# A change to a kernel

A Trainium2 kernel in raw Bass. Each change is traced through the code before it is run; then its result is given, and at the end why.

## The inputs

The reference program's inputs, by name, type and shape:

~~~text
x: float32 [8, 128, 512]
ctx_4096: float32 [8, 128, 512]
mask_BxSxS2_bk0: bool [8, 128, 128]
L0_xattn_position_bias: float32 [32, 128, 128]
L0_xattn_ln_weight: float32 [512]
L0_xattn_w_q: float32 [4096, 512]
L0_xattn_w_k: float32 [4096, 512]
L0_xattn_w_v: float32 [4096, 512]
L0_xattn_w_out: float32 [512, 4096]
L0_ffn_weight: float32 [512, 512]
L0_ffn_bias: float32 [512]
L0_ffn_gate_w: float32 [8, 512]
L0_ffn_in_channel_scale: float32 [8, 512]
L0_ffn_out_channel_scale: float32 [8, 512]
~~~

## The kernel

This version passes the check below. Parts that the changes do not touch are left out, as marked.

~~~python
from contextlib import ExitStack
import concourse.bass as bass
from concourse import mybir
F32 = mybir.dt.float32
F32R = mybir.dt.float32r
BF16 = mybir.dt.bfloat16
ALU = mybir.AluOpType
ACT = mybir.ActivationFunctionType
AX = mybir.AxisListType
P = 128
B = 8
D = 512
DC = D // P
NH = 32
HALF = B // 2
HT = HALF * P
VG = D // P
NG = NH // VG
NPAIR = NH // 2
NVG = NG // 2
E = 8
EPS = 1e-5
STACK = 64
# ... lines 24 to 28 left out
SLOT = {1: 0, 6: 1, 2: 2, 5: 3, 7: 4, 4: 5, 3: 6}
PART = {1: 0, 6: 1, 2: 1, 5: 2, 7: 2, 4: 3, 3: 3}
PARTS = (slice(0, 1), slice(1, 3), slice(3, 5), slice(5, 7))
# ... lines 32 to 35 left out
VALUES = [("V", g, t) for g in range(NVG) for t in range(HALF)]
KEYS = [("K", p) for p in range(NPAIR)]
QUERIES = [("Q", p) for p in range(NPAIR)]
def groups():
    order = KEYS[0:2]
    for g in range(NVG):
        k = 2 + 3 * g
        order = order + VALUES[4 * g:4 * g + 2] + KEYS[k:k + 1] + VALUES[4 * g + 2:4 * g + 4] + KEYS[k + 1:k + 3]
    return order + KEYS[14:] + QUERIES
# ... lines 45 to 51 stand in the diff
    def put(cycle, slot, *found):
        beside.setdefault((cycle, slot), []).extend(found)
    def weights_at(m):
        return at[KEYS[m]] if m < NPAIR else at[QUERIES[m - NPAIR]]
    for m in range(NPAIR + 2):
        k = weights_at(m)
        near = m > 0 and weights_at(m - 1) == k - 1
        if m:
            put(k, 4 if near else 1, ("WX", m + 1, 0))
        put(k, 6 if near else 5, ("WX", m + 1, 1))
        put(k + 1, 1, ("WX", m + 1, 2))
        if m <= NPAIR:
            put(k + 1, 0, ("WL", m + 2, 0))
        put(k + 1, 2, ("WX", m + 1, 3))
        if m <= NPAIR:
            put(k + 1, 2, ("WL", m + 2, 1))
# ... lines 68 to 130 left out
    def product(n, i):
        return [("P", n, i), (READ[i], n)] + ([("SAVE", n, READ[i])] if n < NKV and READ[i] in RESULT else [])
    steps = [("WARM",), ("WS", 0), *[("WX", 0, part) for part in range(4)], ("WL", 1, 0), ("WL", 1, 1), ("VL", 0), ("WS", 1),
             ("CX", 1), ("CX", 2), *product(0, 1), ("CT", "T3"), ("CT", "T1"), ("CX", 7), ("WX", 1, 0), *product(0, 2),
             *product(1, 1), ("CT", "T2"), ("CX", 6), ("P", 0, 7), ("CX", 5), *product(0, 6), ("CT", "T4"), ("CX", 3), ("CX", 4),
             *product(0, 5), *product(0, 7)[1:]]
    for k in range(at[QUERIES[1]] + 1):
# ... lines 138 to 144 left out
        for slot in range(7):
            if slot in new:
                steps += product(k, new[slot])
            if slot in old:
                steps += product(k - 1, old[slot])
            steps += beside.get((k, slot), [])
    def slot(j, early, middle, late, extra=()):
# ... lines 152 to 200 stand in the diff
    group_at = {group: n for n, group in enumerate(GROUPS)}
    def count(*kinds):
        found = [step for step in steps if step[0] in kinds]
        assert len(set(found)) == len(found)
        return {step: n + 1 for n, step in enumerate(found)}
    nth_product = {step[1:]: n for step, n in count("P").items()}
    assert len(nth_product) == 7 * len(GROUPS)
    nth_act_read = count("E1", "C11")
    nth_dve_read = count("E6", "E65", "C22", "C12", "C21")
    nth_out = {step[1:]: n for step, n in count("OUT").items()}
    nth_split = {step[1:]: n for step, n in count("WX").items()}
# ... lines 212 to 216 left out
    unit_at = {unit: j for j, unit in enumerate(UNITS)}
    with ExitStack() as ctx:
# ... lines 219 to 227 left out
        w_stage = sb("w_stage", [P, 8, 2 * P], F32)
        w_hi, w_lo = sb("w_hi", [P, 7, 2 * P], F32R), sb("w_lo", [P, 7, 2 * P], F32R)
        ring = sb("ring", [P, 3, 4, 512], F32)
        mask_neg = sb("mask_neg", [P, B, P], BF16)
        bias_raw = sb("bias_raw", [P, 2, P], F32)
# ... lines 233 to 240 left out
        logit_neg_max = sb("logit_neg_max", [P, B], F32)
# ... lines 242 to 248 left out
        x_hi, x_lo = sb("x_hi", [P, 7, 2, 512], F32R), sb("x_lo", [P, 7, 2, 512], F32R)
        k_first, v_first = sb("k_first", [P, 2, B * P], F32), sb("v_first", [P, B, 2 * P], F32)
        probs, probs_t = sb("probs", [P, 2, HALF, P], F32), sb("probs_t", [P, 2, HALF * P], F32)
        k_second, v_second = sb("k_second", [P, 2, B * P], F32), sb("v_second", [P, B, 2 * P], F32)
        o_hi, o_lo = sb("o_hi", [P, 2, B * P], F32R), sb("o_lo", [P, 2, B * P], F32R)
        wo_raw = sb("wo_raw", [P, 2, D], F32)
        wo_hi, wo_lo = sb("wo_hi", [P, 2, D], F32R), sb("wo_lo", [P, 2, D], F32R)
        ffn_bias_bc = sb("ffn_bias_bc", [P, D], F32)
        scales_raw = sb("scales_raw", [STACK, 2, D], F32)
        routing = sb("routing", [P, B, STACK], F32)
        gate_sb, exps = sb("gate_sb", [P, DC, E], F32), sb("exps", [P, B, E], F32)
        gap = sb("gap", [P, 12 * 256 - 3 * D - B * STACK - DC * E - B * E], F32)
        bias_mask = sb("bias_mask", [P, 2, HALF, P], F32)
        acc = sb("acc", [P, B, D], F32)
        k_tiles, v_tiles = [k_first, k_second], [v_first, v_second]
# ... lines 264 to 266 left out
        mask_words = early[:, 6, 0:B * P // 4].bitcast(mybir.dt.uint32)
        mask_u8 = early[:, 6, 0:B * P // 4].bitcast(mybir.dt.uint8).rearrange("p (b k) -> p b k", k=P)
        scaled_hi = x_hi[:, 0:4].rearrange("p b c t -> p b (c t)")
        scaled_lo = x_lo[:, 0:4].rearrange("p b c t -> p b (c t)")
        sign_w = x_hi[:, 4:6].rearrange("p b c t -> p (b c) t")
# ... lines 272 to 288 stand in the diff
        d_x, d_lnw, d_mask = [sem(f"d_x{n}") for n in range(4)], sem("d_lnw"), sem("d_mask")
        d_acc = sem("d_acc")
        d_k, d_v = [sem("d_k0"), sem("d_k1")], [sem("d_v0"), sem("d_v1")]
        d_bias, d_wo = [sem("d_bias0"), sem("d_bias1")], sem("d_wo")
        d_ffn_w, d_ffn_small, d_out = sem("d_ffn_w"), sem("d_ffn_small"), sem("d_out")
        pe_warm, pe_prod, pe_x, pe_s, pe_t = [sem(n) for n in ("pe_warm", "pe_prod", "pe_x", "pe_s", "pe_t")]
        pe_pv, pe_out, pe_nt, pe_gate, pe_rt = [sem(n) for n in ("pe_pv", "pe_out", "pe_nt", "pe_gate", "pe_rt")]
# ... lines 296 to 298 left out
        a_wo_hi = sem("a_wo_hi")
        a_nt, a_rexp, a_rt, a_os, a_yhi = sem("a_nt"), sem("a_rexp"), sem("a_rt"), sem("a_os"), sem("a_yhi")
# ... lines 301 to 303 left out
        v_chain, v_var, v_ms, v_sign = sem("v_chain"), sem("v_var"), sem("v_ms"), sem("v_sign")
        v_fvar, v_n, v_rmax, v_routing = sem("v_fvar"), sem("v_n"), sem("v_rmax"), sem("v_routing")
        v_y, v_ylo, v_prod, v_stats = sem("v_y"), sem("v_ylo"), sem("v_prod"), sem("v_stats")
        v_scales, v_last_res = sem("v_scales"), sem("v_last_res")
        v_vsum, v_vs4, v_xsum, v_res, v_start = sem("v_vsum"), sem("v_vs4"), sem("v_xsum"), sem("v_res"), sem("v_start")
        g_zero, g_ident, g_bm, g_wsum, g_wlo = sem("g_zero"), sem("g_ident"), sem("g_bm"), sem("g_wsum"), sem("g_wlo")
        g_wo_lo, g_xb, g_res, g_clear = sem("g_wo_lo"), sem("g_xb"), sem("g_res"), sem("g_clear")
# ... lines 311 to 316 stand in the diff
                    parts[step[0]](*step[1:])
        def banks_of(n):
            if n >= NKV + 2:
                return proj_bank
            return (proj_bank, out_bank, s_bank)[(n - NKV) % 3]
# ... lines 322 to 325 left out
        def weights_of(n):
            kind, *index = GROUPS[n]
            return index[0] + (NPAIR if kind == "Q" else 0)
        def group_with(m):
            return group_at[("K", m) if m < NPAIR else ("Q", m - NPAIR)]
        def low_done(m, part):
            if m < ON_POOL:
                return v_wlo, nth_split[m, part]
            return g_wlo, nth_split[m, part] - 4 * ON_POOL
# ... lines 335 to 344 left out
        def last_score(p):
            return max(unit_at[2 * p + k, half] for k in range(2) for half in range(2)) + 1
# ... lines 347 to 354 left out
        def _(sp):
            def pair_weights(m, row):
                w = wk if m < NPAIR else wq
                h = 2 * (m % NPAIR)
                if m and row == 0:
                    sp.wait_ge(*low_done(m - 1, 0))
                    sp.wait_ge(*low_done(m - 1, 1))
                    sp.wait_ge(g_wsum, 4 * m)
                elif m:
                    sp.wait_ge(*low_done(m - 1, 2))
                    sp.wait_ge(*low_done(m - 1, 3))
# ... lines 366 to 380 left out
            def save(n, name):
# ... lines 382 to 387 left out
                else:
                    pair, b = 2 * (2 * index[0] + i), j * HALF + index[1]
# ... lines 390 to 393 left out
            def mask_load():
# ... lines 395 to 397 left out
                sp.dma_start(lnw_bc, ln_w.rearrange("(a n) -> a n", a=1).to_broadcast([P, D])).then_inc(d_lnw, 16)
            def x_load(i):
                if i >= HALF:
                    sp.wait_ge(v_hs, i - HALF + 1)
                sp.dma_start(x_tiles[:, i % HALF], x[i]).then_inc(d_x[i % HALF], 16)
            def keys_and_values(p):
                if p >= NPAIR:
                    return
                saved(group_at["K", p])
                for t in range(HALF):
# ... lines 408 to 411 left out
                elif p == 1:
                    sp.wait_ge(pe_prod, max(last_of(n) for n in range(NKV)))
                else:
                    sp.wait_ge(pe_s, last_score(p - 2))
                sp.dma_start(k_tiles[p % 2][:], k_spill[p]).then_inc(d_k[p % 2], 16)
# ... lines 417 to 426 stand in the diff
                else:
                    sp.wait_ge(g_wo_lo, p)
                sp.dma_start(wo_raw[:], wo[p]).then_inc(d_wo, 16)
            def residual_load():
                sp.wait_ge(pe_x, B)
                for tiles in halves:
                    sp.dma_start(acc[:, tiles], x[tiles].rearrange("b t n -> t b n")).then_inc(d_acc, 16)
            def small_loads():
                sp.wait_ge(g_clear, 1)
                sp.dma_start(ffn_bias_bc[:], ffn_bias.rearrange("(a n) -> a n", a=1).to_broadcast([P, D])).then_inc(d_ffn_small, 16)
# ... lines 437 to 447 stand in the diff
                else:
# ... lines 449 to 455 stand in the diff
            pool.memset(ident[:], 0.0).then_inc(g_zero, 1)
            pool.wait_ge(g_zero, 1)
            pool.affine_select(out=ident[:], in_=ident[:], compare_op=ALU.not_equal, fill=1.0, base=0,
                               pattern=[[-1, P]], channel_multiplier=1).then_inc(g_ident, 1)
            def pair_sums(m):
                for row in range(2):
                    pool.wait_ge(d_w[row], 16 * (m + 1))
                pool.tensor_tensor(w_stage[:, 4], w_stage[:, 0], w_stage[:, 5], ALU.subtract).then_inc(g_wsum, 1)
                pool.wait_ge(g_wsum, 4 * m + 1)
                pool.tensor_tensor(w_stage[:, 1], w_stage[:, 6], w_stage[:, 4], ALU.subtract).then_inc(g_wsum, 1)
                pool.tensor_tensor(w_stage[:, 3], w_stage[:, 5], w_stage[:, 6], ALU.add).then_inc(g_wsum, 1)
                pool.wait_ge(g_wsum, 4 * m + 2)
                pool.tensor_tensor(w_stage[:, 7], w_stage[:, 2], w_stage[:, 1], ALU.subtract).then_inc(g_wsum, 1)
            def query_weights_low(m, part):
                if m < ON_POOL:
                    return
                hi, lo = split_tiles(m, part)
# ... lines 473 to 490 stand in the diff
                pool.memset(routing[:], 0.0).then_inc(g_clear, 1)
            def ffn_bias_on(i):
                if i == 0:
                    pool.wait_ge(d_ffn_small, 80)
                pool.wait_ge(v_n, i + 1)
                pool.tensor_tensor(acc[:, i, :], acc[:, i, :], ffn_bias_bc[:], ALU.add).then_inc(g_xb, 1)
            def last_sum(i):
# ... lines 498 to 501 left out
                pool.tensor_tensor(acc[:, i, :], acc[:, i, :], res_tiles[:, i % 2, :], ALU.add).then_inc(g_res, 1)
            walk({"WS": pair_sums, "WX": query_weights_low, "BM": bias_and_mask, "WO": output_weights_low, "SMALL": clear,
                  "NT": ffn_bias_on, "M": last_sum})
        @block.scalar
        def _(act):
            def first_read(n):
                act.wait_ge(pe_prod, nth_product[n, 1])
                if n >= 3 and n - 3 < NKV:
                    act.wait_ge(d_save[n % 3], 64 * (n // 3))
                elif n >= 3:
                    act.wait_ge(pe_s, last_score(n - 3 - NKV))
                act.activation(ring[:, n % 3, 0], banks_of(n)[0][:], ACT.Copy).then_inc(a_read, 1)
            def c11(n):
                act.wait_ge(pe_prod, nth_product[n, 2])
                act.activation(ring[:, n % 3, RESULT["C11"]], banks_of(n)[0][:], ACT.Copy).then_inc(a_read, 1)
            def weights_high(m, part):
                hi, _ = split_tiles(m, part)
                if part == 0:
                    act.wait_ge(d_w[0], 16 * (m + 1))
                else:
                    act.wait_ge(g_wsum, 4 * m + {1: 2, 2: 3, 3: 4}[part])
# ... lines 523 to 525 left out
                if before >= 0:
                    for i in SLOT:
                        if PART[i] == part:
                            act.wait_ge(pe_prod, nth_product[group_with(before), i])
                act.activation(hi, w_stage[:, STAGED[part]], ACT.Copy).then_inc(a_whi, 1)
            def values_high(g, i):
# ... lines 532 to 537 left out
                if g:
                    act.wait_ge(pe_prod, nth_product[group_at["V", g - 1, HALF - 1], i])
                act.activation(v_hi[:, SLOT[i]], V_SOURCE[i], ACT.Copy).then_inc(a_vhi, 1)
            def ctx_high(i):
# ... lines 542 to 545 left out
                act.activation(c_hi[:, SLOT[i]], CTX_SOURCE[i], ACT.Copy).then_inc(a_chi, 1)
# ... lines 547 to 555 left out
            def x_transposed(i):
# ... lines 557 to 560 left out
                act.activation(big_stage[:, 2 * half:2 * half + 2, :, t * P:(t + 1) * P].rearrange("p b c t -> p (b c) t"),
                               x_bank[i % 2][:].rearrange("p (c t) -> p c t", c=DC), ACT.Copy).then_inc(a_xt, 1)
            def x_high(i):
# ... lines 564 to 567 left out
                act.wait_ge(pe_prod, nth_product[group_at["V", NVG - 1, HALF - 1], i])
                act.activation(x_hi[:, SLOT[i]], X_SOURCE[i], ACT.Copy).then_inc(a_xhi, 1)
            def exponentials(j):
                act.wait_ge(v_max, j + 1)
                for b in range(HALF):
                    col = j % 2 * HALF + b
                    last = act.activation(probs[:, j % 2, b, :], probs[:, j % 2, b, :], ACT.Exp,
                                          bias=neg_max[:, col:col + 1], accum_out=row_sum[:, col:col + 1])
                last.then_inc(a_exp, 1)
            def transposed(j):
# ... lines 578 to 580 left out
                act.activation(probs_t[:, j % 2, :], t_bank[:], ACT.Copy).then_inc(a_pt, 1)
            def out_high(j):
                h, half = UNITS[j]
                act.wait_ge(pe_pv, j + 1)
                if h >= 2:
                    act.wait_ge(pe_out, max(nth_out[h // 2 - 1, half * HALF + b] for b in range(HALF)))
# ... lines 587 to 604 stand in the diff
                act.wait_ge(pe_rt, p + 1)
                if p >= 2:
                    act.wait_ge(pe_scale, 2 * (p - 1))
                    act.wait_ge(pe_os, 2 * (p - 1))
                act.activation(routing_t[:, p % 2, :], s_bank[0][0:STACK, 0:2 * P], ACT.Copy).then_inc(a_rt, 1)
            def scaled_high(p):
                toks = slice(2 * p * P, 2 * (p + 1) * P)
                for k in range(2):
                    act.wait_ge(v_y, 2 * p + k + 1)
                    act.activation(scaled_hi[:, 2 * k:2 * k + 2, toks], y_tiles[k].rearrange("p (c t) -> p c t", c=2),
                                   ACT.Copy).then_inc(a_yhi, 1)
            def out_scale(i):
                act.wait_ge(pe_os, i + 1)
                if i >= 4:
                    act.wait_ge(v_prod, i - 3)
                act.activation(out_scale_tiles[:, i % 4, :], out_bank[1][:], ACT.Copy).then_inc(a_os, 1)
            walk({"E1": first_read, "C11": c11, "WX": weights_high, "VX": values_high, "CX": ctx_high, "LN": layer_roots,
                  "RMS": rms_roots, "X": x_transposed, "XX": x_high, "EXP": exponentials, "T": transposed, "PV": out_high,
                  "WO": output_weights_high, "LN2": ffn_root, "TX": ffn_transposed, "G": router_exponentials,
                  "RTC": routing_transposed, "YL": scaled_high, "OS": out_scale})
        @block.vector
        def _(dve):
# ... lines 627 to 631 left out
            def e6(n):
                dve.wait_ge(pe_prod, nth_product[n, 6])
                dve.wait_ge(*read_done("E1", n))
                dve.tensor_tensor(ring[:, n % 3, 2], banks_of(n)[1][:], ring[:, n % 3, 0], ALU.add).then_inc(v_read, 1)
            def e65(n):
                dve.wait_ge(pe_prod, nth_product[n, 5])
                dve.tensor_tensor(ring[:, n % 3, 3], banks_of(n)[1][:], ring[:, n % 3, 0], ALU.add).then_inc(v_read, 1)
            def c22(n):
                dve.wait_ge(pe_prod, nth_product[n, 7])
                dve.wait_ge(*read_done("E65", n))
                dve.tensor_tensor(ring[:, n % 3, 3], banks_of(n)[0][:], ring[:, n % 3, 3], ALU.add).then_inc(v_read, 1)
            def c12(n):
                dve.wait_ge(pe_prod, nth_product[n, 3])
                dve.tensor_tensor(ring[:, n % 3, 0], banks_of(n)[1][:], ring[:, n % 3, 0], ALU.add).then_inc(v_read, 1)
            def c21(n):
                dve.wait_ge(pe_prod, nth_product[n, 4])
                dve.wait_ge(*read_done("E6", n))
                dve.tensor_tensor(ring[:, n % 3, 2], banks_of(n)[0][:], ring[:, n % 3, 2], ALU.add).then_inc(v_read, 1)
            def key_weights_low(m, part):
                if m >= ON_POOL:
                    return
                hi, lo = split_tiles(m, part)
                dve.wait_ge(a_whi, nth_split[m, part])
                dve.tensor_tensor(lo, w_stage[:, STAGED[part]], hi.bitcast(F32), ALU.subtract).then_inc(v_wlo, 1)
            def values_low(g, i):
                dve.wait_ge(a_vhi, nth_value_split[g, i])
                dve.tensor_tensor(v_lo[:, SLOT[i]], V_SOURCE[i], v_hi[:, SLOT[i]].bitcast(F32), ALU.subtract).then_inc(v_vlo, 1)
            def value_sums(g):
# ... lines 660 to 664 left out
                dve.tensor_tensor(big_stage[:, 2], big_stage[:, 0], big_stage[:, 2], ALU.subtract).then_inc(v_vsum, 1)
                dve.wait_ge(v_vsum, 3 * g + 2)
                dve.tensor_tensor(big_stage[:, 5], big_stage[:, 3], big_stage[:, 2], ALU.subtract).then_inc(v_vsum, 1)
            def value_last_sum(g):
                dve.wait_ge(v_vlo, nth_value_split[g, 5])
                dve.wait_ge(v_vsum, 3 * g + 3)
                dve.tensor_tensor(big_stage[:, 4], big_stage[:, 1], big_stage[:, 5], ALU.subtract).then_inc(v_vs4, 1)
            def ctx_sum(name):
                if name == "T3":
                    dve.wait_ge(d_ctx[2], 16)
                    dve.wait_ge(d_ctx[3], 16)
                    dve.tensor_tensor(c_sums[:, 0], c_raw[:, 3], c_raw[:, 2], ALU.subtract).then_inc(v_csum, 1)
                elif name == "T1":
                    dve.wait_ge(d_ctx[0], 16)
                    dve.tensor_tensor(c_sums[:, 1], c_raw[:, 2], c_raw[:, 0], ALU.subtract).then_inc(v_csum, 1)
# ... lines 680 to 703 left out
            def variances(half, ready):
                for i in range(B)[halves[half]]:
                    last = dve.bn_aggr(mean_var[:, i, :], stats[:, i, :])
                link(last)
                dve.tensor_scalar(var_eps[:, halves[half]], mean_var[:, halves[half], 1], EPS, None, ALU.add).then_inc(ready, 1)
            def input_statistics(half):
                for i in range(B)[halves[half]]:
                    dve.wait_ge(d_x[i % HALF], 16 * (half + 1))
                    last = dve.bn_stats(stats[:, i, :], x_tiles[:, i % HALF, :])
                link(last)
                variances(half, v_var)
            def mean_squares(half):
                tiles = halves[half]
# ... lines 717 to 721 left out
            def rms_reciprocals(half):
                dve.wait_ge(a_sqrt, ROOTS["rms", half])
                tiles = halves[half]
# ... lines 725 to 730 left out
            def normed(i):
                if i:
                    dve.wait_ge(v_h, i)
                dve.tensor_scalar(hs_tile, x_tiles[:, i % HALF, :], mean_var[:, i, 0:1], rstd[:, i:i + 1],
                                  ALU.subtract, ALU.mult).then_inc(v_hs, 1)
# ... lines 736 to 742 left out
            def x_low(i):
                dve.wait_ge(a_xhi, nth_x_split[i])
                dve.tensor_tensor(x_lo[:, SLOT[i]], X_SOURCE[i], x_hi[:, SLOT[i]].bitcast(F32), ALU.subtract).then_inc(v_xlo, 1)
            def residual(i):
                dve.wait_ge(d_acc, 16 * (i // HALF + 1))
# ... lines 748 to 750 left out
            def masks():
                dve.wait_ge(d_mask, 16)
                dve.tensor_scalar(mask_neg[:], mask_u8, -1.0, MASKED, ALU.add, ALU.mult).then_inc(v_mask, 1)
                dve.tensor_reduce(row_valid[:], mask_u8, axis=AX.X, op=ALU.max).then_inc(v_mask, 1)
            def scores(j):
                dve.wait_ge(pe_s, j + 1)
                dve.wait_ge(g_bm, j + 1)
# ... lines 758 to 762 left out
                dve.tensor_tensor(probs[:, j % 2], s_bank[j % 2][:].rearrange("p (b k) -> p b k", b=HALF),
                                  bias_mask[:, j % 2], ALU.add).then_inc(v_score, 1)
                dve.wait_ge(v_score, j + 1)
                dve.tensor_reduce(neg_max[:, halves[j % 2]], probs[:, j % 2], axis=AX.X, op=ALU.max, negate=True).then_inc(v_max, 1)
# ... lines 767 to 773 left out
            def out_low(j):
                h, half = UNITS[j]
                dve.wait_ge(a_ohi, j + 1)
                part = slice(half * HT, (half + 1) * HT)
                dve.tensor_tensor(o_lo[:, h % 2, part], o_bank[:], o_hi[:, h % 2, part].bitcast(F32),
                                  ALU.subtract).then_inc(v_olo, 1)
# ... lines 780 to 787 left out
            def signs(c):
                if c == 0:
                    dve.wait_ge(d_ffn_w, 16)
                    dve.wait_ge(pe_prod, 7 * len(GROUPS))
                    dve.wait_ge(pe_s, last_score(LAST - 2))
                link(dve.tensor_scalar(ffn_neg[:, c, :], ffn_raw[:, c, :], 0.0, None, ALU.is_lt))
                dve.scalar_tensor_tensor(out=sign_w[:, c, :], in0=ffn_raw[:, c, :], scalar=0.0, in1=ffn_neg[:, c, :],
                                         op0=ALU.is_gt, op1=ALU.subtract).then_inc(v_sign, 1)
            def ffn_statistics(b):
                dve.wait_ge(v_acc, nth_out[LAST, b])
                dve.bn_stats(stats[:, b, :], acc[:, b, :]).then_inc(v_stats, 1)
            def ffn_norms(half):
                dve.wait_ge(v_stats, (half + 1) * HALF)
                variances(half, v_fvar)
            def normal_tile(i):
                if i % HALF == 0:
                    tiles = halves[i // HALF]
# ... lines 805 to 811 stand in the diff
                                  ALU.subtract, ALU.mult).then_inc(v_n, 1)
            def split_scales():
                dve.wait_ge(d_ffn_small, 80)
                link(dve.tensor_copy(scales_split, scales_raw[:]))
                low = slice(32, 32 + E)
                dve.tensor_tensor(scales_split[low], scales_raw[low], scales_split[low].bitcast(F32),
                                  ALU.subtract).then_inc(v_scales, 1)
# ... lines 819 to 825 stand in the diff
                dve.wait_ge(a_rexp, p + 1)
                if p == 0:
                    dve.wait_ge(g_clear, 2)
                link(dve.reciprocal(exps_inv[:, pair], exps_sum[:, pair]))
                for i in (2 * p, 2 * p + 1):
                    high = routing[:, i, :].rearrange("p (a r) -> p a r", a=2)[:, :, 0:E]
                    last = dve.tensor_scalar(high.bitcast(F32R), exps[:, i, None, :].to_broadcast([P, 2, E]), exps_inv[:, i:i + 1],
                                             None, ALU.mult)
                link(last)
                for i in (2 * p, 2 * p + 1):
                    last = dve.scalar_tensor_tensor(out=routing[:, i, E:2 * E], in0=exps[:, i, :], scalar=exps_inv[:, i:i + 1],
                                                    in1=routing[:, i, 0:E], op0=ALU.mult, op1=ALU.subtract)
                last.then_inc(v_routing, 1)
            def scale_tiles(p):
                pair = slice(2 * p % 4, 2 * p % 4 + 2)
# ... lines 841 to 852 stand in the diff
                for k in range(2):
                    chunks = slice(2 * k, 2 * k + 2)
                    dve.wait_ge(a_yhi, 2 * p + k + 1)
                    dve.tensor_tensor(scaled_lo[:, chunks, toks], y_tiles[k].rearrange("p (c t) -> p c t", c=2),
                                      scaled_hi[:, chunks, toks].bitcast(F32), ALU.subtract).then_inc(v_ylo, 1)
            def scale_product(i):
# ... lines 859 to 862 left out
                dve.tensor_tensor(res_tiles[:, i % 2, :], proj_bank[i % 2][:], out_scale_tiles[:, i % 4, :],
                                  ALU.mult).then_inc(v_prod, 1)
                if i == B - 1:
                    dve.wait_ge(v_prod, B)
                    dve.wait_ge(g_xb, B)
                    dve.tensor_tensor(acc[:, i, :], acc[:, i, :], res_tiles[:, i % 2, :], ALU.add).then_inc(v_last_res, 1)
# ... lines 869 to 873 left out
                  "SCALES": split_scales, "G": logit_maxima, "ROUTE": route, "Y": scale_tiles, "YL": scaled_low, "M": scale_product})
        @block.tensor
        def _(pe):
            freed = {}
            def take(bank_tensor):
                if bank_tensor.name in freed:
                    pe.wait_ge(*freed[bank_tensor.name])
                return bank_tensor
            def read_by(bank_tensor, semaphore, value):
                freed[bank_tensor.name] = (semaphore, value)
            def both(pair, *index):
                return pair[0][index], pair[1][index]
            everything = slice(None)
            def three(to, pairs, done, first=True):
                for n, ((left_hi, left_lo), (right_hi, right_lo)) in enumerate(pairs):
                    pe.matmul(to[:], left_hi, right_hi, start=first and n == 0, stop=False, skip_group_check=True)
                    pe.matmul(to[:], left_lo, right_hi, start=False, stop=False, skip_group_check=True)
                    last = pe.matmul(to[:], left_hi, right_lo, start=False, stop=n == len(pairs) - 1, skip_group_check=True)
                last.then_inc(done, 1)
            def product(n, i):
                kind, *index = GROUPS[n]
                to = take(banks_of(n)[0 if i in FIRST_BANK else 1])
                acts, ready = ((x_hi, x_lo), (v_xlo, nth_x_split[i])) if kind == "Q" else ((c_hi, c_lo), ctx_low_done(i))
                if n in (0, NKV):
                    pe.wait_ge(*ready)
                if kind == "V":
                    if index[1] == 0:
                        pe.wait_ge(v_vlo, nth_value_split[index[0], i])
                    toks = slice(index[1] * P, (index[1] + 1) * P)
                    pairs = [(both(acts, everything, SLOT[i], c, toks), both((v_hi, v_lo), everything, SLOT[i], c)) for c in range(2)]
                else:
                    m = weights_of(n)
                    pe.wait_ge(*low_done(m, PART[i]))
                    weights = split_tiles(m, PART[i])
                    slot = SLOT[i] - PARTS[PART[i]].start
                    pairs = [(both(weights, everything, slot, slice(c * P, (c + 1) * P)), both(acts, everything, SLOT[i], c))
                             for c in range(2)]
                three(to, pairs, pe_prod, i in STARTS)
                read_by(to, *read_done(READ[i], n))
            def warm_up():
                pe.wait_ge(g_ident, 1)
                for _ in range(WARM_UP):
                    last = pe.transpose(s_bank[0][:, 0:P], ident[:], ident[:])
                last.then_inc(pe_warm, 1)
                pe.wait_ge(pe_warm, 1)
            def transpose_tile(to, tile, done):
                for c in range(DC):
                    last = pe.transpose(to[:, c * P:(c + 1) * P], tile[:, c * P:(c + 1) * P], ident[:])
                last.then_inc(done, 1)
# ... lines 923 to 926 left out
            def score(j):
# ... lines 928 to 934 left out
                for b in range(HALF):
                    keys = k_tiles[p % 2][:, i, half * HT + b * P:half * HT + (b + 1) * P]
                    last = pe.matmul(to[:, b * P:(b + 1) * P], queries[:, b * P:(b + 1) * P], keys, start=True, stop=True)
                last.then_inc(pe_s, 1)
                read_by(to, v_score, j + 1)
            def transpose_probs(j):
                pe.wait_ge(v_probs, j + 1)
                to = take(t_bank)
                for b in range(HALF):
                    last = pe.transpose(to[:, b * P:(b + 1) * P], probs[:, j % 2, b, :], ident[:])
                last.then_inc(pe_t, 1)
                read_by(to, a_pt, j + 1)
            def probs_times_values(j):
                h, half = UNITS[j]
# ... lines 949 to 951 left out
                to = take(o_bank)
                for b in range(HALF):
                    last = pe.matmul(to[:, b * P:(b + 1) * P], v_tiles[p % 2][:, half * HALF + b, i * P:(i + 1) * P],
                                     probs_t[:, j % 2, b * P:(b + 1) * P], start=True, stop=True)
                last.then_inc(pe_pv, 1)
# ... lines 957 to 977 stand in the diff
                        last = pe.matmul(to[:, i % 2 * E:i % 2 * E + E], nt_tiles[:, i % 4, c * P:(c + 1) * P], gate_sb[:, c, :],
                                         start=c == 0, stop=c == DC - 1)
                last.then_inc(pe_gate, 1)
                read_by(to, a_rexp, p + 1)
            def transpose_routing(p):
                pe.wait_ge(v_routing, p + 1)
                to = take(s_bank[0])
                for i in (2 * p, 2 * p + 1):
                    last = pe.transpose(to[0:STACK, i % 2 * P:(i % 2 + 1) * P], routing[:, i, :], ident[:])
                last.then_inc(pe_rt, 1)
                read_by(to, a_rt, p + 1)
            def routed_scales(p):
                pe.wait_ge(a_rt, p + 1)
# ... lines 991 to 997 stand in the diff
                    last.then_inc(pe_scale, 1)
                    read_by(to, v_y, 2 * p + k + 1)
            def routed_out_scale(i):
                to = take(out_bank[1])
                pe.matmul(to[:], routing_t[:, i // 2 % 2, i % 2 * P:(i % 2 + 1) * P], scales_split[:, 1, :], start=True,
                          stop=True).then_inc(pe_os, 1)
                read_by(to, a_os, i + 1)
            def ffn_product(i):
                if i == 0:
                    pe.wait_ge(v_sign, DC)
                to = take(proj_bank[i % 2])
                toks = slice(i * P, (i + 1) * P)
                for c in range(DC):
# ... lines 1011 to 1013 left out
                    last = pe.matmul(to[:], scaled_lo[:, c, toks], sign_w[:, c, :], start=False, stop=c == DC - 1)
                last.then_inc(pe_ffn, 1)
# ... lines 1016 to 1048 left out
~~~

## The check

Each version is built for the chip and then run in the instruction-level simulator with its race detector on. The run must end, and the outputs must be finite and agree with the reference within bounds. A version can fail by a data race, a semaphore race, a deadlock, NaN or inf, wrong values, a read of memory that it has not written, or a refusal by the build. The simulator fills memory that was never written with NaN and refuses most reads of bytes that still belong to an earlier tile.

## Change 1, to the kernel above

~~~diff
--- before.py
+++ after.py
@@ -45,7 +45,11 @@
 GROUPS = groups()
 NKV = 2 * NPAIR
 LAST = NPAIR - 1
-UNITS = [(h, half) for h in range(NH - 2) for half in range(2)] + [(NH - 2, 0), (NH - 1, 0), (NH - 2, 1), (NH - 1, 1)]
+SPLIT = NH - 4
+UNITS = [(h, half) for h in range(SPLIT) for half in range(2)] + [(h, half) for half in range(2) for h in range(SPLIT, NH)]
+BIASES = list(range(SPLIT)) + 2 * list(range(SPLIT, NH))
+def bias_of(j):
+    return j // 2 if j < 2 * SPLIT else j - SPLIT
 def schedule():
     at = {group: n for n, group in enumerate(GROUPS)}
     beside = {}
@@ -152,49 +156,49 @@
         nxt = [("S", j + 1), ("EXP", j + 1)] if j + 1 < len(UNITS) else []
         norm = [("N", j + 1)] if j + 1 < len(UNITS) else []
         bias = [("BM", j + 2)] if j + 2 < len(UNITS) else []
-        load = [("BL", (j + 5) // 2)] if j % 2 and (j + 5) // 2 < NH else []
+        load = []
+        if 1 <= bias_of(j + 2) < len(BIASES) - 2 and bias_of(j + 2) != bias_of(j + 3):
+            load = [("BL", bias_of(j + 2) + 2)]
         return [*nxt, *early, *bias, *load, ("T", j), *middle, *norm, *extra, ("PV", j), *late]
     def outs(p, *which):
         return [("OUT", p, b) for b in which]
     q = at[QUERIES[0]]
-    for p in range(NPAIR):
+    for p in range(SPLIT // 2):
         j = 4 * p
         n = q + p + 2
-        has = n < len(GROUPS)
-        prod = {i: product(n, i) if has else [] for i in SLOT}
+        prod = {i: product(n, i) for i in SLOT}
         m = NPAIR + p + 2
-        def split(*parts):
-            return [("WX", m, part) for part in parts] if has else []
+        load, sums = [], []
+        if n + 1 < len(GROUPS):
+            load = [("WL", m + 1, 0), ("WL", m + 1, 1)]
+            sums = [("WS", m + 1), ("WX", m + 1, 0)]
         if p == 0:
             first = q + 1
-            steps += slot(j, product(first, 7) + prod[1], product(first, 3), [], [*split(2)])
-            steps += slot(j + 1, prod[6] + product(first, 4), prod[2], [("WO", p)], [*split(3)])
-        elif p < LAST:
-            o = p - 1
-            steps += slot(j, outs(o, 3, 4), prod[1], outs(o, 5), [*split(1)])
-            steps += slot(j + 1, outs(o, 6) + prod[6], outs(o, 7), prod[2] + [("WO", p)], [*split(2, 3)])
-        if p < LAST:
-            load = [("WL", m + 1, 0), ("WL", m + 1, 1)] if n + 1 < len(GROUPS) else []
-            sums = [("WS", m + 1), ("WX", m + 1, 0)] if n + 1 < len(GROUPS) else []
-            steps += slot(j + 2, prod[5] + prod[7], prod[3], [], [("WOL", p + 1), *load])
-            steps += slot(j + 3, prod[4] + outs(p, 0), outs(p, 1), outs(p, 2), [("KV", p + 2), *sums])
+            steps += slot(j, product(first, 7) + prod[1], product(first, 3), [], [("WX", m, 2)])
+            steps += slot(j + 1, prod[6] + product(first, 4), prod[2], [("WO", p)], [("WX", m, 3)])
         else:
             o = p - 1
-            steps += [("SIGN", c) for c in range(2)]
-            steps += slot(j, outs(o, 3, 4), outs(o, 5), [], [("SIGN", 2)])
-            steps += slot(j + 1, outs(o, 6), outs(o, 7), [("WO", p)], [("SIGN", 3), ("SCALES",)])
-            steps += slot(j + 2, outs(p, 0), outs(p, 1), [])
-            steps += [("ST", 0), ("ST", 1)]
-            steps += slot(j + 3, outs(p, 2), outs(p, 3), [])
-            steps += [("ST", 2), ("ST", 3), ("LN2", 0)]
-    p = LAST
-    steps += [("NT", 0), ("NT", 1), ("OUT", p, 4), ("ST", 4), ("TX", 0), ("TX", 1), ("NT", 2), ("NT", 3), ("OUT", p, 5),
-              ("G", 0), ("ST", 5), ("TX", 2), ("TX", 3), ("ROUTE", 0), ("OUT", p, 6), ("RT", 0), ("RTC", 0), ("ST", 6), ("G", 1),
-              ("R", 0), ("ROUTE", 1), ("RTC", 1), ("Y", 0), ("OUT", p, 7), ("YL", 0), ("RT", 1), ("ST", 7), ("R", 1), ("OS", 0),
-              ("LN2", 1), ("NT", 4), ("NT", 5), ("Y", 1), ("NT", 6), ("NT", 7), ("M", 0), ("OS", 1), ("M", 1), ("TX", 4), ("TX", 5),
-              ("YL", 1), ("G", 2), ("ROUTE", 2), ("TX", 6), ("TX", 7), ("OS", 2), ("M", 2), ("RT", 2), ("RTC", 2), ("G", 3), ("R", 2),
-              ("OS", 3), ("Y", 2), ("YL", 2), ("ROUTE", 3), ("M", 3), ("OS", 4), ("M", 4), ("RT", 3), ("RTC", 3), ("OS", 5), ("R", 3),
-              ("Y", 3), ("YL", 3), ("M", 5), ("OS", 6), ("M", 6), ("OS", 7), ("M", 7)]
+            steps += slot(j, outs(o, 3, 4), prod[1], outs(o, 5), [("WX", m, 1)])
+            steps += slot(j + 1, outs(o, 6) + prod[6], outs(o, 7), prod[2] + [("WO", p)], [("WX", m, 2), ("WX", m, 3)])
+        steps += slot(j + 2, prod[5] + prod[7], prod[3], [], [("WOL", p + 1), *load])
+        steps += slot(j + 3, prod[4] + outs(p, 0), outs(p, 1), outs(p, 2), [("KV", p + 2), *sums])
+    j = 2 * SPLIT
+    a, b, c = SPLIT // 2 - 1, SPLIT // 2, SPLIT // 2 + 1
+    steps += [("FW",)]
+    steps += slot(j, outs(a, 3), outs(a, 4), [], [("WO", b), ("SIGN", 0), ("WOL", c)])
+    steps += slot(j + 1, [], outs(a, 5), [], [("SIGN", 1), ("WO", c)])
+    steps += slot(j + 2, outs(b, 0), outs(b, 1, 2, 3), [], [("SIGN", 2)])
+    steps += slot(j + 3, outs(a, 6), outs(a, 7), [], [("SIGN", 3), ("SCALES",)])
+    steps += slot(j + 4, [], outs(c, 0, 1), [], [])
+    steps += slot(j + 5, outs(c, 2), outs(c, 3), [], [("ST", 0), ("ST", 1)])
+    steps += slot(j + 6, outs(b, 4, 5) + [("ST", 2), ("ST", 3), ("LN2", 0)], outs(b, 6, 7), [("NT", 2), ("NT", 3)], [("NT", 0), ("NT", 1)])
+    steps += slot(j + 7, [("TX", 0), ("TX", 1)], [("TX", 2), ("TX", 3)], [("G", 0), ("G", 1)])
+    steps += [*outs(c, 4), ("ST", 4), ("ROUTE", 0), *outs(c, 5), ("RT", 0), ("RTC", 0), ("ST", 5), ("ROUTE", 1), *outs(c, 6), ("ST", 6),
+              ("R", 0), ("RT", 1), ("RTC", 1), *outs(c, 7), ("ST", 7), ("LN2", 1), ("Y", 0), ("R", 1), ("YL", 0), ("OS", 0), ("OS", 1),
+              ("NT", 4), ("NT", 5), ("M", 0), ("TX", 4), ("TX", 5), ("Y", 1), ("NT", 6), ("NT", 7), ("M", 1), ("G", 2), ("YL", 1),
+              ("TX", 6), ("TX", 7), ("ROUTE", 2), ("OS", 2), ("M", 2), ("G", 3), ("RT", 2), ("RTC", 2), ("ROUTE", 3), ("OS", 3), ("R", 2),
+              ("M", 3), ("RT", 3), ("RTC", 3), ("Y", 2), ("YL", 2), ("OS", 4), ("R", 3), ("OS", 5), ("M", 4), ("Y", 3), ("YL", 3), ("M", 5),
+              ("OS", 6), ("M", 6), ("OS", 7), ("M", 7)]
     return steps
 def xattn_ffn(nc, x, ctx_t, mask, pos_bias, ln_w, wq, wk, wv, wo, ffn_w, ffn_bias, gate_t, scales, out):
     steps = schedule()
@@ -272,17 +276,16 @@
         routing_t = x_hi[0:STACK, 6, 0].rearrange("p (a t) -> p a t", a=2)
         scales_split = x_lo[0:STACK, 4]
         ffn_raw = w_stage[:].rearrange("p (c h) t -> p c (h t)", h=2)
-        y_tiles = [w_stage[:, 2 * k:2 * k + 2].rearrange("p h t -> p (h t)") for k in range(2)]
-        res_tiles = w_stage[:, 4:8].rearrange("p (r h) t -> p r (h t)", h=2)
+        nt_tiles = ffn_raw
+        y_tiles = [wo_raw[:, k] for k in range(2)]
+        res_tiles = k_first[:, 0].rearrange("p (r n) -> p r n", r=2)
         ffn_neg = ring[:, (NKV + LAST - 2) % 3]
-        n_tiles = ring[:, (NKV + LAST - 1) % 3]
-        nt_tiles = k_first[:].rearrange("p h (r n) -> p (h r) n", r=2)
+        n_tiles = ffn_neg
         out_scale_tiles = v_first[:].rearrange("p (i r) n -> p i (r n)", r=2)
         proj_bank = [bank("proj0"), bank("proj1")]
         out_bank = [bank("out0"), bank("out1")]
         s_bank = [bank("s0"), bank("s1")]
         t_bank, o_bank = bank("t"), bank("o")
-        in_scale_bank = [o_bank, s_bank[1]]
         x_bank = [t_bank, o_bank]
         d_w, d_big, d_ctx = [sem("d_w0"), sem("d_w1")], sem("d_big"), [sem(f"d_ctx{n}") for n in range(4)]
         d_save = [sem(f"d_save{n}") for n in range(3)]
@@ -311,6 +314,18 @@
         ON_POOL = NPAIR + 3
         halves = [slice(0, HALF), slice(HALF, B)]
         ROOTS = {("ln", 0): 1, ("rms", 0): 2, ("ln", 1): 3, ("rms", 1): 4, ("ffn", 0): 5, ("ffn", 1): 6}
+        def output_tiles(p):
+            if p == SPLIT // 2:
+                return [tiles[:, 0:4].rearrange("p (k a) t -> p k (a t)", a=2) for tiles in (w_hi, w_lo)]
+            if p == SPLIT // 2 + 1:
+                return x_lo[:, 5], x_lo[:, 6]
+            return wo_hi[:], wo_lo[:]
+        def ffn_bank(i):
+            return proj_bank[i % 2] if i < HALF else s_bank[i % 2]
+        def gate_bank(p):
+            return proj_bank[p] if p < 2 else t_bank
+        def in_scale_bank(p, k):
+            return proj_bank[k] if p == 0 else (o_bank, s_bank[1])[k]
         def walk(parts):
             for step in steps:
                 if step[0] in parts:
@@ -417,10 +432,10 @@
                 if p >= 2:
                     sp.wait_ge(pe_pv, last_score(p - 2))
                 sp.dma_start(v_tiles[p % 2][:], v_spill[p]).then_inc(d_v[p % 2], 16)
-            def bias_load(h):
-                if h >= 2:
-                    sp.wait_ge(g_bm, max(unit_at[h - 2, half] for half in range(2)) + 1)
-                sp.dma_start(bias_raw[:, h % 2], pos_bias[h]).then_inc(d_bias[h % 2], 16)
+            def bias_load(i):
+                if i >= 2:
+                    sp.wait_ge(g_bm, max(j for j in range(len(UNITS)) if bias_of(j) == i - 2) + 1)
+                sp.dma_start(bias_raw[:, i % 2], pos_bias[BIASES[i]]).then_inc(d_bias[i % 2], 16)
             def output_weights(p):
                 if p == 0:
                     sp.wait_ge(pe_prod, max(last_of(n) for n in range(NKV)))
@@ -437,11 +452,10 @@
                 for row in (0, E, 32):
                     sp.dma_start(scales_raw[row:row + E], scales).then_inc(d_ffn_small, 16)
                 sp.dma_start(gate_sb[:], gate_t).then_inc(d_ffn_small, 16)
-            def ffn_weights(c):
-                if c == 0:
-                    for part in range(4):
-                        sp.wait_ge(*low_done(2 * NPAIR - 1, part))
-                    sp.dma_start(ffn_raw, ffn_w).then_inc(d_ffn_w, 16)
+            def ffn_weights():
+                for part in range(4):
+                    sp.wait_ge(*low_done(2 * NPAIR - 1, part))
+                sp.dma_start(ffn_raw, ffn_w).then_inc(d_ffn_w, 16)
             def store(i):
                 if i < B - 1:
                     sp.wait_ge(g_res, i + 1)
@@ -449,7 +463,7 @@
                     sp.wait_ge(v_last_res, 1)
                 sp.dma_start(out[i], acc[:, i, :]).then_inc(d_out, 16)
             walk({"WL": pair_weights, "VL": value_weights, "SAVE": save, "ML": mask_load, "XL": x_load, "KV": keys_and_values,
-                  "BL": bias_load, "WOL": output_weights, "AL": residual_load, "SMALL": small_loads, "SIGN": ffn_weights, "M": store})
+                  "BL": bias_load, "WOL": output_weights, "AL": residual_load, "SMALL": small_loads, "FW": ffn_weights, "M": store})
             sp.wait_ge(d_out, 16 * B)
         @block.gpsimd
         def _(pool):
@@ -473,18 +487,19 @@
                 pool.wait_ge(a_whi, nth_split[m, part])
                 pool.tensor_tensor(lo, w_stage[:, STAGED[part]], hi.bitcast(F32), ALU.subtract).then_inc(g_wlo, 1)
             def bias_and_mask(j):
-                h, half = UNITS[j]
-                pool.wait_ge(d_bias[h % 2], 16 * (h // 2 + 1))
+                half, i = UNITS[j][1], bias_of(j)
+                pool.wait_ge(d_bias[i % 2], 16 * (i // 2 + 1))
                 if j < 2:
                     pool.wait_ge(v_mask, 2)
                     pool.wait_ge(pe_prod, last_of(group_with(NPAIR - 1)))
                 else:
                     pool.wait_ge(v_score, j - 1)
-                pool.tensor_tensor(bias_mask[:, j % 2], bias_raw[:, h % 2][:, None, :].to_broadcast([P, HALF, P]),
+                pool.tensor_tensor(bias_mask[:, j % 2], bias_raw[:, i % 2][:, None, :].to_broadcast([P, HALF, P]),
                                    mask_neg[:, halves[half], :], ALU.add).then_inc(g_bm, 1)
             def output_weights_low(p):
+                hi, lo = output_tiles(p)
                 pool.wait_ge(a_wo_hi, p + 1)
-                pool.tensor_tensor(wo_lo[:], wo_raw[:], wo_hi[:].bitcast(F32), ALU.subtract).then_inc(g_wo_lo, 1)
+                pool.tensor_tensor(lo, wo_raw[:], hi.bitcast(F32), ALU.subtract).then_inc(g_wo_lo, 1)
             def clear():
                 pool.wait_ge(pe_prod, max(last_of(n) for n in range(NKV)))
                 pool.memset(scales_raw[:], 0.0).then_inc(g_clear, 1)
@@ -587,18 +602,20 @@
                 act.activation(o_hi[:, h % 2, half * HT:(half + 1) * HT], o_bank[:], ACT.Copy).then_inc(a_ohi, 1)
             def output_weights_high(p):
                 act.wait_ge(d_wo, 16 * (p + 1))
-                if p:
+                if p >= SPLIT // 2:
+                    act.wait_ge(pe_prod, 7 * len(GROUPS))
+                elif p:
                     act.wait_ge(pe_out, max(nth_out[p - 1, b] for b in range(B)))
-                act.activation(wo_hi[:], wo_raw[:], ACT.Copy).then_inc(a_wo_hi, 1)
+                act.activation(output_tiles(p)[0], wo_raw[:], ACT.Copy).then_inc(a_wo_hi, 1)
             def ffn_transposed(i):
                 act.wait_ge(pe_nt, i + 1)
                 if i >= 4:
                     act.wait_ge(v_y, 2 * (i // 2 - 1))
-                act.activation(nt_tiles[:, i % 4, :], s_bank[i % 2][:], ACT.Copy).then_inc(a_nt, 1)
+                act.activation(nt_tiles[:, i % 4, :], ffn_bank(i)[:], ACT.Copy).then_inc(a_nt, 1)
             def router_exponentials(p):
                 act.wait_ge(v_rmax, p + 1)
                 for i in (2 * p, 2 * p + 1):
-                    last = act.activation(exps[:, i, :], t_bank[:, i % 2 * E:i % 2 * E + E], ACT.Exp,
+                    last = act.activation(exps[:, i, :], gate_bank(p)[:, i % 2 * E:i % 2 * E + E], ACT.Exp,
                                           bias=logit_neg_max[:, i:i + 1], accum_out=exps_sum[:, i:i + 1])
                 last.then_inc(a_rexp, 1)
             def routing_transposed(p):
@@ -805,7 +822,7 @@
                     dve.wait_ge(a_sqrt, ROOTS["ffn", i // HALF])
                     link(dve.reciprocal(rstd[:, tiles], std[:, tiles]))
                 if i < 4:
-                    dve.wait_ge(pe_s, last_score(LAST - 1))
+                    dve.wait_ge(v_sign, DC)
                 else:
                     dve.wait_ge(pe_nt, i - 3)
                 dve.tensor_scalar(n_tiles[:, i % 4, :], acc[:, i, :], mean_var[:, i, 0:1], rstd[:, i:i + 1],
@@ -819,7 +836,7 @@
             def logit_maxima(p):
                 pair = slice(2 * p, 2 * p + 2)
                 dve.wait_ge(pe_gate, p + 1)
-                dve.tensor_reduce(logit_neg_max[:, pair], t_bank[:, 0:2 * E].rearrange("p (t e) -> p t e", t=2), axis=AX.X,
+                dve.tensor_reduce(logit_neg_max[:, pair], gate_bank(p)[:, 0:2 * E].rearrange("p (t e) -> p t e", t=2), axis=AX.X,
                                   op=ALU.max, negate=True).then_inc(v_rmax, 1)
             def route(p):
                 pair = slice(2 * p, 2 * p + 2)
@@ -841,12 +858,12 @@
                 for k in range(2):
                     dve.wait_ge(pe_scale, 2 * p + k + 1)
                     if p == 0:
-                        dve.wait_ge(v_sign, DC)
+                        dve.wait_ge(g_wo_lo, NPAIR)
                     else:
                         dve.wait_ge(v_ylo, 2 * p - 1 + k)
                     nt_pair = nt_tiles[:, pair, :].rearrange("p r (c t) -> p c r t", c=DC)[:, 2 * k:2 * k + 2]
                     dve.tensor_tensor(y_tiles[k].rearrange("p (c r t) -> p c r t", c=2, r=2),
-                                      in_scale_bank[k][:].rearrange("p (c r t) -> p c r t", c=2, r=2), nt_pair,
+                                      in_scale_bank(p, k)[:].rearrange("p (c r t) -> p c r t", c=2, r=2), nt_pair,
                                       ALU.mult).then_inc(v_y, 1)
             def scaled_low(p):
                 toks = slice(2 * p * P, 2 * (p + 1) * P)
@@ -957,21 +974,22 @@
                 read_by(to, v_olo, j + 1)
             def output(p, b):
                 n = nth_out[p, b]
+                tiles = output_tiles(p)
                 pe.wait_ge(g_wo_lo, p + 1)
                 pe.wait_ge(v_olo, max(unit_at[2 * p + k, b // HALF] for k in range(2)) + 1)
                 to = take(out_bank[n % 2])
                 toks = slice(b * P, (b + 1) * P)
-                three(to, [(both((o_hi, o_lo), everything, k, toks), both((wo_hi, wo_lo), everything, k, everything))
+                three(to, [(both((o_hi, o_lo), everything, k, toks), both(tiles, everything, k, everything))
                            for k in range(2)], pe_out)
                 read_by(to, v_acc, n)
             def ffn_transpose(i):
                 pe.wait_ge(v_n, i + 1)
-                transpose_tile(take(s_bank[i % 2]), n_tiles[:, i % 4, :], pe_nt)
-                read_by(s_bank[i % 2], a_nt, i + 1)
+                transpose_tile(take(ffn_bank(i)), n_tiles[:, i % 4, :], pe_nt)
+                read_by(ffn_bank(i), a_nt, i + 1)
             def router(p):
                 if p == 0:
                     pe.wait_ge(d_ffn_small, 80)
-                to = take(t_bank)
+                to = take(gate_bank(p))
                 for i in (2 * p, 2 * p + 1):
                     pe.wait_ge(a_nt, i + 1)
                     for c in range(DC):
@@ -991,7 +1009,7 @@
                 if p == 0:
                     pe.wait_ge(v_scales, 1)
                 for k in range(2):
-                    to = take(in_scale_bank[k])
+                    to = take(in_scale_bank(p, k))
                     for c in (2 * k, 2 * k + 1):
                         last = pe.matmul(to[:, c % 2 * 2 * P:(c % 2 + 1) * 2 * P], scales_split[:, 0, c * P:(c + 1) * P],
                                          routing_t[:, p % 2, :], start=True, stop=True)
~~~

### Trace

1. Inventory, in diff order.
- `SPLIT` = 28, `UNITS` reordered, `BIASES` (36 entries), `bias_of`.
- `slot`: the `BL` rule. `schedule`: loop to p = 13, then eight hand-written slots j = 56..63 and a tail.
- Aliases: `nt_tiles` to w_stage, `y_tiles` to wo_raw, `res_tiles` to k_first, `n_tiles` to `ffn_neg`'s ring third.
- Helpers `output_tiles`, `ffn_bank`, `gate_bank`, `in_scale_bank(p, k)`.
- SP: `bias_load`, `ffn_weights` under `FW`. Pool: bias index, wo low tiles.
- ACT: wo high wait, TX and G banks. DVE: `v_sign`, gate bank, `g_wo_lo`. PE: the same banks and tiles.

2. Units. j = 0..55 are heads 0..27. j = 56..59 are heads 28..31 half 0, and 60..63 are half 1. `bias_of` gives 28 at 56 and 35 at 63. `BIASES[32]` is 28, matching j = 60, and `BIASES[35]` is 31.
Loads: slot 1 gives `bias_of(3)` = 1, `bias_of(4)` = 2, so BL 3, as before. Slot 53 gives BL 29, 54 BL 30, 55 BL 31, and 59 gives BL 35; slot 60 has 34 and stops. No gap.
BL 30 waits `g_bm` for j = 56, value 57, and BM 56 stands earlier in slot 54. BL 32 waits 59, and BM 58 stands earlier in slot 56. A second increment of one `d_bias` comes only after the former index was consumed, so `16 * (i // 2 + 1)` is met by one set only.

3. Do all projections still run? There are 48 groups and q = 32; p = 13 gives n = 47. `load` is empty only there, so m + 1 reaches 31 at p = 12. All 336 products are listed before slot 56.

4. Output steps: pair 13 gets b = 0,1,2 in slot 55; 3,4 in 56; 5 in 57; 6,7 in 59. Pair 14 gets 0..3 in 58 and 4..7 in 62. Pair 15 gets 0,1 in 60; 2,3 in 61; 4..7 in the tail. Each appears once.
Readiness: OUT(14,0) waits `v_olo` 58, from units 56 and 57, and PV 57 is in slot 57. OUT(15,0) waits 60, after PV 59. OUT(14,4) waits 62, after PV 61. OUT(15,4) waits 64, after PV 63.
Overwrites of `o_hi`: unit 56 waits for OUT(13,3), listed early in slot 56. Unit 58 waits for OUT(14,3), in the middle of 58. Unit 60 waits for OUT(13,7), in 59. Unit 62 waits for OUT(14,7), in the middle of 62. All precede their PV, so no cycle here.
Each tile still receives pairs 13, 14, 15 in that order. The accumulation body is left out; the distance between additions to tile 3 is now six outputs. No verdict can rest on that hidden wait.

5. Tiles of wo. Pair 14 uses `w_hi[:, 0:4]`, 4 x 256 regrouped to [P, 2, 512], the shape of `wo_raw`. Pair 15 uses x_lo slots 5 and 6, each [P, 2, 512] F32R. Could a product still read them? ACT waits `pe_prod` for `7 * len(GROUPS)`, which covers the last matmul and, through `low_done`, Pool's last read of `w_hi`. Pool writes the low half after `a_wo_hi`. `sign_w` is x_hi 4:6, `scales_split` is x_lo 4 and `scaled_lo` is x_lo 0:4, so nothing overlaps 5 and 6. Pair 13 keeps `wo_hi` until slot 59, and neither later pair writes it.
Loading: WOL 14 is in slot 54 after WO 13. WOL 15 is in slot 56, waiting `g_wo_lo` 15 from WO 14 just before it. WO 15 is in 57. SP reaches WOL 15 after KV 15 (`pe_pv` 56, PV 55), FW and BL 32; each is satisfiable without WO 15.

6. w_stage. `ffn_weights` waits the four low splits of m = 31, the last readers. SIGN 0 in slot 56 waits `d_ffn_w` and `pe_s` 56. Ring third (45) % 3 = 0 holds pair 13's queries, and S 55 is the last to read them. Pairs 14 and 15 hold thirds 1 and 2, live to unit 63, and are untouched.
`normal_tile` then waits `v_sign` 4 before reusing third 0. ACT's first write of `nt_tiles` over `ffn_raw` waits `pe_nt`, behind `v_n`, behind `v_sign` 4. That carries the last sign read.
For i = 4 it waits `v_y` 2. That Y follows `pe_scale` 2, later on PE than router 0, so both readers of nt tiles 0,1 are done. For i = 6, `v_y` 4 does the same. The Trainium skill's "TensorE: Matmul & The Clock Gate" states that matmuls complete in program order, which this chain uses.

7. `y_tiles` on wo_raw: Y 0 waits `g_wo_lo` 16, after the final ACT and Pool reads. Later pairs wait `v_ylo`, itself behind `a_yhi`. `res_tiles` on `k_first[:, 0]` is 1024 elements as 2 x 512. Pair 14 reads `k_first` through unit 61, and the product's result is needed before DVE writes, so the scores are finished. `v_first` is last read by PV 61; `out_scale` waits `pe_os`, later on PE.

8. Banks. TX 0,1 take proj0,1 after the last projection read; TX 2,3 after `a_nt` 1,2. G 0 takes proj0 at `a_nt` 3, G 1 takes proj1 at `a_nt` 4. DVE reads first and ACT only after `v_rmax`, so two engines do not meet on one bank, which "PSUM — Partial Sum Buffer" of the Trainium skill says raises a collision. R 0 waits `a_rexp` 1 and 2. M 0 waits `v_y` 1.
G 2 takes t_bank at `a_pt` 64. R 1 takes o_bank at `v_olo` 64 and s1 at `v_score` 64.

9. TX 5 takes s1, freed by R 1 at `v_y` 4, yet Y 1 is listed after TX 5. Is it a cycle? DVE reaches Y 1 through NT 4 and NT 5 (`pe_nt` 1, 2) and M 0, whose PE product and ACT OS 0 precede TX 5. Y 1 needs `pe_scale` 4 (R 1, earlier) and `v_ylo` 2. None needs TX 5; PE merely waits.
TX 7 waits `a_nt` 6, R 2 waits `a_nt` 8 on s1, R 3 waits `v_y` 5 and 6 from Y 2, listed before it. RTC 3 waits `pe_scale` 4 and `pe_os` 4; OS 3 is before it. RTC 2 waits `pe_os` 2. OS 4 follows R 2 and OS 6 follows R 3. Closed.

10. Slots 62, 63. LN2 0 needs four statistics: ST 0,1 in 61 and ST 2,3 in early 62, each after its last output. NT 2,3 come after PV 62, and TX 2 after that. ACT runs G 0 and G 1 after PV 63. These need only PE G and DVE G, which also follow PV 63. Pool's bias add on acc tiles 0..3 waits `v_n`, and no output to those tiles remains. NT 4 follows LN2 1, which follows ST 7. YL 1, 2 and 3 precede M 2, M 4 and M 6.

11. Weighing. No fault was met. The riskiest access is ACT's write of pair 14's weights over `w_hi` while attention continues; `act.wait_ge(pe_prod, 7 * len(GROUPS))` closes it. The wait of TX 5 on Y 1 has no return edge. What remains is the hidden accumulation wait and hidden aliases. The forecast is a pass.

Verdict before the run: it passes the check (chance of passing: 84 in 100).

### Result

The version passed the check. It also gave the right result on a Trainium2 chip.

## Why change 1 passed

A near version deadlocked:

~~~text
DeadlockException: Deadlock detected!
simulate(): machine quiescent with 25 timeline(s) still parked — deadlock:
  core 0 I-1027: parked on SemWait { wait: SyncWait { sync_type: semaphore, id: 122, ant_name: Some("d_bias1"), wait_mode: sem_ge_imm, wait_value: Some(32), wait_reg: None }, receive_overhead_ns: 8 }
  core 0 I-2120: parked on SemWait { wait: SyncWait { sync_type: semaphore, id: 163, ant_name: Some("v_max"), wait_mode: sem_ge_imm, wait_value: Some(7), wait_reg: None }, receive_overhead_ns: 8 }
[cut]
~~~

From that version to this one:

~~~diff
--- before.py
+++ after.py
@@ -158,5 +158,5 @@
         bias = [("BM", j + 2)] if j + 2 < len(UNITS) else []
         load = []
-        if 2 <= bias_of(j + 2) < len(BIASES) - 2 and bias_of(j + 2) != bias_of(j + 3):
+        if 1 <= bias_of(j + 2) < len(BIASES) - 2 and bias_of(j + 2) != bias_of(j + 3):
             load = [("BL", bias_of(j + 2) + 2)]
         return [*nxt, *early, *bias, *load, ("T", j), *middle, *norm, *extra, ("PV", j), *late]
@@ -325,8 +325,6 @@
         def gate_bank(p):
             return proj_bank[p] if p < 2 else t_bank
-        def routing_bank(p):
-            return proj_bank[p] if p < 2 else s_bank[0]
         def in_scale_bank(p, k):
-            return proj_bank[k] if p < 2 else (o_bank, s_bank[1])[k]
+            return proj_bank[k] if p == 0 else (o_bank, s_bank[1])[k]
         def walk(parts):
             for step in steps:
@@ -626,5 +624,5 @@
                     act.wait_ge(pe_scale, 2 * (p - 1))
                     act.wait_ge(pe_os, 2 * (p - 1))
-                act.activation(routing_t[:, p % 2, :], routing_bank(p)[0:STACK, 0:2 * P], ACT.Copy).then_inc(a_rt, 1)
+                act.activation(routing_t[:, p % 2, :], s_bank[0][0:STACK, 0:2 * P], ACT.Copy).then_inc(a_rt, 1)
             def scaled_high(p):
                 toks = slice(2 * p * P, 2 * (p + 1) * P)
@@ -1002,5 +1000,5 @@
             def transpose_routing(p):
                 pe.wait_ge(v_routing, p + 1)
-                to = take(routing_bank(p))
+                to = take(s_bank[0])
                 for i in (2 * p, 2 * p + 1):
                     last = pe.transpose(to[0:STACK, i % 2 * P:(i % 2 + 1) * P], routing[:, i, :], ident[:])
~~~

The bias loads were where this could most easily break. They are now issued by a rule on `bias_of` instead of on odd `j`, while Pool counts `16 * (i // 2 + 1)` per parity. With `1 <= bias_of(j + 2)`, slot 1 sees `bias_of(3)` = 1 and `bias_of(4)` = 2 and issues `("BL", 3)`, as the old `(j + 5) // 2` did.

The near version has `2 <=` there, so slot 1 issues nothing and index 3 is never loaded. `bias_and_mask(6)` has i = 3 and waits for `d_bias1` at 32, which is the printed wait of I-1027. The next odd load, index 5, could raise that semaphore, but it waits for `g_bm` 8 (last unit of index 3 is j = 7, plus 1). `g_bm` therefore stops at 6, `scores(6)` waits for 7, and `exponentials(6)` waits for `v_max` 7, likely I-2120.

The rule comes from the code and the message: each counted wait needs its own load, issued before anything that depends on that wait. The near version's other hunks move routing and scale banks in the tail, far beyond unit 6. The message shows nothing about them; that bank choice alone was not run.

The lower end needs the first loads, whose lines are left out; the pass and the stop at 32 fit indices 0 to 2 being loaded there.

The trace in hindsight. The forecast was right. Step 2 decided it: it recounted slot 1 to BL 3 and slots 53, 54, 55 and 59 to BL 29, 30, 31 and 35, and checked that the waits 57 and 59 of BL 30 and BL 32 follow BM 56 and BM 58. That is the exact place where the near version breaks. Step 4 left the accumulation wait open because its lines are left out; the pass settles it for the simulator, and the chip run gave the right values. Step 9's worry that TX 5 waits for `v_y` 4, listed later, is settled too: the run ended.

To carry over. When the rule that issues prefetches in a static schedule is rewritten, list the indices it issues at both ends of its range and match each to the semaphore count its consumer waits for. Then check whether a later load on the same semaphore is itself held behind that consumer.
